# A change to a kernel

A Trainium2 kernel in Tile for eight cores. Each change is traced through the code before it is run; then its result is given, and at the end why.

## The inputs

From the reference program:

~~~python
kernel_name = 'mk_seq_preln_d1_jaxref_r4_b820ba'
~~~

The reference program's inputs, by name, type and shape, before any split over the cores:

~~~text
L0_attn_x: bfloat16 [4, 1024, 256]
L0_attn_wq: bfloat16 [256, 256]
L0_attn_bq: bfloat16 [256]
L0_attn_wk: bfloat16 [256, 256]
L0_attn_bk: bfloat16 [256]
L0_attn_wv: bfloat16 [256, 256]
L0_attn_bv: bfloat16 [256]
L0_attn_wo: bfloat16 [256, 256]
L0_attn_bo: bfloat16 [256]
L0_ffn_wqkv: bfloat16 [2, 256, 1536]
L0_ffn_q_scale: bfloat16 [2, 64]
L0_ffn_k_scale: bfloat16 [2, 64]
L0_ffn_wo: bfloat16 [2, 512, 256]
L0_ffn_ln_g: bfloat16 [2, 256]
L0_ffn_ln_b: bfloat16 [2, 256]
L0_ffn_w1: bfloat16 [2, 256, 1364]
L0_ffn_b1: bfloat16 [2, 1364]
L0_ffn_w2: bfloat16 [2, 682, 256]
L0_ffn_b2: bfloat16 [2, 256]
~~~

## The kernel

This version passes the check below. Lines that stand in the diff are not repeated here, as marked.

~~~python
import numpy as np
import ml_dtypes
import concourse.bass as bass
import concourse.tile as tile
from concourse import mybir
from concourse.libnrt import (
    PhysicalAddress,
    get_dma_mask_from_physical,
    logical_to_physical_core_id,
)
F32 = mybir.dt.float32
BF = mybir.dt.bfloat16
AF = mybir.ActivationFunctionType
OP = mybir.AluOpType
# ... lines 15 to 21 stand in the diff
    return {
        "L0_attn_x": (("core_a", "core_b"), None, None),
        "L0_attn_wq": (None, hb),
        "L0_attn_wk": (None, hb),
        "L0_attn_wv": (None, hb),
        "L0_attn_bq": (hb,),
        "L0_attn_bk": (hb,),
        "L0_attn_bv": (hb,),
    }
def _bf(a):
    return np.ascontiguousarray(a.astype(np.float32)).astype(ml_dtypes.bfloat16)
def _consts():
    p = np.arange(128)
    ident = np.eye(128)
    ones = np.full((128, 128), 1.0 / 256.0)
    blk = (p[:, None] // 32 == np.arange(4)[None, :]).astype(np.float64)
    one_col = np.ones((128, 128))
    key, qry = p[:, None], p[None, :]
    mask = np.concatenate([np.where(key >= qry, 0.0, -1e9), np.where(key <= qry, 0.0, -1e9)], axis=1)
    fixed = np.concatenate([ident, ones, blk, one_col, mask], axis=1)
    half = np.arange(0, 64, 2, dtype=np.float64)
    inv_freq = 1.0 / 10000.0 ** (half / 64.0)
    t = np.arange(-128, 512, dtype=np.float64)
    ang = inv_freq[:, None] * t[None, :]
    base = (half + 0.4 * 64) / (1.4 * 64)
    sc = base[:, None] ** ((t[None, :] - 192.0) / 64.0)
    tab = np.stack(
# ... lines 49 to 56 stand in the diff
def _peer(arm, rank):
    base = arm.logical - arm.logical % 8
    phys = logical_to_physical_core_id(base + rank, arm.node_id_4, trn_type="TRN2")
    pa = PhysicalAddress.from_phys(phys)
    return pa, get_dma_mask_from_physical(arm.pa.phys, phys)
def kernel(tc, ins, outs):
    nc = tc.nc
    V, A, P, T, S = nc.vector, nc.scalar, nc.gpsimd, nc.tensor, nc.sync
    x, out = ins["L0_attn_x"], outs[0]
    c_fix, c_tab, c_hsel, c_hm = _consts()
    d_fix = nc.inline_tensor(c_fix, "c_fix")
    d_tab = nc.inline_tensor(c_tab, "c_tab")
    d_hsel = nc.inline_tensor(c_hsel, "c_hsel")
    d_hm = nc.inline_tensor(c_hm, "c_hm")
    pid = S.partition_id()
    par = S.snap(pid % 2)
    from contextlib import ExitStack
# ... lines 74 to 84 stand in the diff
        return ps1.tile(shape or [128, 512], dt, name="pm", tag="m")
# ... lines 86 to 100 stand in the diff
    for n in ("attn_bq", "attn_bk", "attn_bo", "ffn_q_scale", "ffn_k_scale", "ffn_ln_g", "ffn_ln_b", "ffn_b2", "ffn_b1"):
        ap = ins["L0_" + n]
        size = int(np.prod(ap.shape))
        src = ap[:] if len(ap.shape) == 1 else ap[:, :].flatten()
        (P if n in ("attn_bq", "attn_bk") else S).dma_start(out=vrow[0:1, cur : cur + size], in_=src.unsqueeze(0))
        voff[n] = cur
# ... lines 107 to 113 stand in the diff
    xo = cp.tile([128, 5, 256], BF, name="xo")
    S.dma_start(out=xo[:, 0, :], in_=x[0, bass.ds(par * 384, 128), :])
    S.dma_start(
        out=xo[:, 1:5, :], in_=x[0, bass.ds(par * 512, 512), :].rearrange("(w p) d -> p w d", p=128)
    )
    xrow = cp.tile([1, 256], BF, name="xrow")
    S.dma_start(out=xrow[:], in_=x[0, bass.ds(par * 383, 1), :])
    woa = cp.tile([128, 2, 256], BF, name="woa")
    S.dma_start(out=woa[:], in_=ins["L0_attn_wo"][:, :].rearrange("(c p) d -> p c d", p=128))
    wqkv = cp.tile([128, 2, 2, 1536], BF, name="wqkv")
    wo = cp.tile([128, 2, 4, 256], BF, name="wo")
    w1 = cp.tile([128, 2, 2, 1364], BF, name="w1")
    w2 = cp.tile([128, 2, 6, 256], BF, name="w2")
    tab = cp.tile([128, 4, 640], BF, name="tab")
    S.dma_start(out=tab[:], in_=d_tab[:, :, :])
    for l in range(2):
        S.dma_start(out=wqkv[:, l], in_=ins["L0_ffn_wqkv"][l].rearrange("(c p) d -> p c d", p=128))
        S.dma_start(out=w1[:, l], in_=ins["L0_ffn_w1"][l].rearrange("(c p) d -> p c d", p=128))
        S.dma_start(out=wo[:, l], in_=ins["L0_ffn_wo"][l].rearrange("(c p) d -> p c d", p=128))
        S.dma_start(
            out=w2[:, l, 0:5], in_=ins["L0_ffn_w2"][l, 0:640, :].rearrange("(c p) d -> p c d", p=128)
        )
        S.dma_start(out=w2[0:42, l, 5], in_=ins["L0_ffn_w2"][l, 640:682, :])
    def col(dst, off, width=128, start=True, stop=True):
        T.matmul(dst, lhsT=vrow[0:1, off : off + width], rhs=onec[0:1, 0:1], start=start, stop=stop)
    ca = cp.tile([128, 4], F32, name="ca")
    pc = pm([128, 4])
    col(pc[:, 0:1], voff["attn_bq"])
    col(pc[:, 1:2], voff["attn_bk"])
    col(pc[:, 2:3], voff["attn_bo"])
    col(pc[:, 3:4], voff["attn_bo"] + 128)
    V.tensor_copy(out=ca[:], in_=pc[:])
    eps = cp.tile([128, 1], F32, name="eps")
# ... lines 147 to 177 stand in the diff
            T.matmul(pk[:], lhsT=wa[:, 1, c, :], rhs=zt[:, c, sl], start=c == 0, stop=c == 1)
        A.activation(out=kT[:, sl], in_=pk[:], func=AF.Identity, bias=ca[:, 1:2])
        pqq = pq()
        for c in range(2):
# ... lines 182 to 188 stand in the diff
            w = b * 4 + i
            for c in range(2):
                T.matmul(
                    pv[:, i, :], lhsT=zt[:, c, w * 128 : w * 128 + 128], rhs=wa[:, 2, c, :], start=c == 0, stop=c == 1
                )
        V.tensor_tensor(
            out=va[:, b * 4 : b * 4 + 4, :, 0:16],
            in0=pv[:].rearrange("p w (h d) -> p w h d", d=16),
            in1=bvb[:].rearrange("p (h d) -> p h d", d=16).unsqueeze(1).to_broadcast([128, 4, 8, 16]),
# ... lines 198 to 217 stand in the diff
                    channel_multiplier=-1,
                )
            for h in range(8):
                T.matmul(
                    po[:, h, :], lhsT=pe[:, h, :], rhs=va[:, kb, h, :], start=zero, stop=kb == kbs[-1],
                    skip_group_check=True,
                )
                zero = False
        rc = wk2.tile([128, 8], F32, name="rc")
        V.reciprocal(out=rc[:], in_=po[:, :, 16])
        on = wk2.tile([128, 8, 16], BF, name="on")
        V.tensor_tensor(
            out=on[:], in0=po[:, :, 0:16], in1=rc[:].unsqueeze(2).to_broadcast([128, 8, 16]), op=OP.mult
        )
        op_ = pm([128, 128], BF)
# ... lines 233 to 271 stand in the diff
                T.matmul(
                    pc[:, 2 * i + ab : 2 * i + ab + 1],
                    lhsT=qsx[0:1, i, l, ab].rearrange("p h d -> p (h d)"),
                    rhs=onec[0:1, 0:1], start=True, stop=True,
                )
        for i, n in enumerate(("ffn_ln_g", "ffn_ln_b", "ffn_b2")):
            for c in range(2):
                col(pc[:, 4 + 2 * i + c : 5 + 2 * i + c], voff[n] + l * 256 + c * 128)
        cl = cp.tile([128, 10], F32, name=f"cl{l}")
        V.tensor_copy(out=cl[:], in_=pc[:])
        lb = cp.tile([128, 2], BF, name=f"lb{l}")
        V.tensor_copy(out=lb[:], in_=cl[:, 6:8])
        pb = pm([128, 12])
        for i in range(12):
            o = (i // 6) * HID + (i % 6) * 128
            w = 128 if i % 6 < 5 else 42
            col(pb[0:w, i : i + 1], voff["ffn_b1"] + l * 1364 + o, w, True, False)
            for c in range(2):
                T.matmul(
                    pb[0:w, i : i + 1], lhsT=w1[:, l, c, o : o + w], rhs=lb[:, c : c + 1], start=False, stop=c == 1
                )
        b1 = cp.tile([128, 12], F32, name=f"b1{l}")
        for g in range(2):
            V.tensor_copy(out=b1[:, 6 * g : 6 * g + 5], in_=pb[:, 6 * g : 6 * g + 5])
            V.tensor_copy(out=b1[0:42, 6 * g + 5 : 6 * g + 6], in_=pb[0:42, 6 * g + 5 : 6 * g + 6])
        for c in range(2):
            V.tensor_scalar(out=w1[:, l, c, :], in0=w1[:, l, c, :], scalar1=cl[:, 4 + c : 5 + c], scalar2=None, op0=OP.mult)
        tcs = cp.tile([128, 2, 2, 640], BF, name=f"tc{l}")
        tss = cp.tile([128, 2, 2, 640], BF, name=f"ts{l}")
        for k in range(2):
            for ab in range(2):
                P.tensor_scalar(
                    out=tcs[:, ab, k, :], in0=tab[:, 2 * k, :], scalar1=cl[:, 2 * k + ab : 2 * k + ab + 1], scalar2=1.0,
                    op0=OP.mult, op1=OP.mult,
                )
                P.tensor_scalar(
                    out=tss[:, ab, k, :], in0=tab[:, 2 * k + 1, :], scalar1=cl[:, 2 * k + 1 - ab : 2 * k + 2 - ab],
                    scalar2=-1.0 if ab == 0 else 1.0, op0=OP.mult, op1=OP.mult,
                )
# ... lines 311 to 318 stand in the diff
        xc = wk2.tile([128, 2, n], BF, name="xc", tag=f"xc{n}")
        for c in range(2):
            V.tensor_tensor(out=xc[:, c, :], in0=src[c], in1=pmn[:], op=OP.subtract)
        sq = wk2.tile([128, 2, n], BF, name="lsq", tag=f"lsq{n}")
        V.tensor_tensor(out=sq[:], in0=xc[:], in1=xc[:], op=OP.mult)
        pvr = pm([128, n])
        for c in range(2):
            T.matmul(pvr[:], lhsT=ones, rhs=sq[:, c, :], start=c == 0, stop=c == 1)
        lr = wk2.tile([128, n], F32, name="lr", tag=f"lr{n}")
# ... lines 328 to 337 stand in the diff
                T.matmul(
# ... lines 339 to 364 stand in the diff
                pa, mask = _peer(arm, r ^ 1)
                n = 0
                for d, s_ in pairs:
# ... lines 368 to 558 stand in the diff
    ps = logical_to_physical_core_id(base + src, arm.node_id_4, trn_type="TRN2")
    pd = logical_to_physical_core_id(base + dst, arm.node_id_4, trn_type="TRN2")
    return bin(get_dma_mask_from_physical(ps, pd)).count("1")
~~~

## The check

Each version is built for the chip and then run in the instruction-level simulator with its race detector on. The run must end, and the outputs must be finite and agree with the reference within bounds. A version can fail by a data race, a semaphore race, a deadlock, NaN or inf, wrong values, a read of memory that it has not written, or a refusal by the build. The simulator fills memory that was never written with NaN and refuses most reads of bytes that still belong to an earlier tile. Tile gives a tile its slot at its first write; tiles of one tag take their slots in the order in which the code first writes them, while other ready work may be reordered; a deadlock over slots is found when the kernel is built. The race detector takes semaphore waits and drains, with what follows from them, as order. Queue order serves between TensorE's matmuls and transposes, except in the row-tile case below; on another engine it does not order a compute instruction's write after an earlier compute instruction's read, whatever the distance. It also counts as data races, when nothing orders them, two engines on one PSUM bank and 32-partition quadrant, reads included; two matmuls from different row tiles of one tiling mode into one bank and quadrant; and two Pool instructions in which different Q7 cores both read or both write the same 16 partitions, the cores being counted from each operand's start partition. A wait on an engine's compute instruction covers its earlier compute instructions. Most reads of SBUF or PSUM bytes last written under another tensor's name are refused, padding included.

## Change 1, to the kernel above

~~~diff
--- before.py
+++ after.py
@@ -15,7 +15,8 @@
 POOL = mybir.EngineType.Pool
 GROUPS = [list(range(8))]
 HID = 682
-NT = 641
+C0 = 32
+NT = C0 + 640
 LN2 = float(np.log(2.0))
 def input_shard_spec():
     hb = "hbm"
@@ -49,8 +50,7 @@
         [np.cos(ang) * sc * 8.0, np.sin(ang) * sc * 8.0, np.cos(ang) / sc, np.sin(ang) / sc], axis=1
     )
     tab = np.tile(tab, (4, 1, 1))
-    hsel = np.zeros((128, 8))
-    hsel[p, p // 16] = 1.0
+    hsel = np.stack([p % 32 < 16, p % 32 >= 16], axis=1)
     hm = np.zeros((8, 128, 1))
     hm[1::2] = 1.0
     return _bf(fixed), _bf(tab), hsel.astype(np.float32), hm.astype(np.float32)
@@ -74,11 +74,14 @@
     es = ExitStack()
     cp = es.enter_context(tc.sbuf_pool(name="const", bufs=1))
     wk2 = es.enter_context(tc.sbuf_pool(name="work", bufs=2))
-    wk3 = es.enter_context(tc.sbuf_pool(name="work3", bufs=3))
-    ps2 = es.enter_context(tc.psum_pool(name="ps2", bufs=2))
+    wk4 = es.enter_context(tc.sbuf_pool(name="work4", bufs=4))
+    psS = es.enter_context(tc.psum_pool(name="psS", bufs=1))
     ps1 = es.enter_context(tc.psum_pool(name="ps1", bufs=2))
-    def pS():
-        return ps2.tile([128, 2, 512], F32, name="pS", tag="S")
+    sp = psS.tile([128, 4, 2, 256], F32, name="sp")
+    turn = [0]
+    def half():
+        turn[0] ^= 1
+        return sp[:, :, turn[0], :]
     def pq(shape=None, dt=F32):
         return ps1.tile(shape or [128, 512], dt, name="pq", tag="q")
     def pm(shape=None, dt=F32):
@@ -86,15 +89,15 @@
     A.preload_act_table_set("natural_log_exp_and_others")
     xt = cp.tile([128, 8, 256], BF, name="xt")
     xv = x[0].rearrange("(w p) d -> p w d", p=128)
-    for j in range(4):
-        S.dma_start(out=xt[:, 2 * j : 2 * j + 2, :], in_=xv[:, 2 * j : 2 * j + 2, :])
     fix = cp.tile([128, 644], BF, name="fix")
-    S.dma_start(out=fix[:], in_=d_fix[:, :])
     ident, ones, blk, onec = fix[:, 0:128], fix[:, 128:256], fix[:, 256:260], fix[:, 260:388]
     maskt = fix[:, 388:644]
     wa = cp.tile([128, 3, 2, 128], BF, name="wa")
+    for j in range(4):
+        S.dma_start(out=xt[:, 2 * j : 2 * j + 2, :], in_=xv[:, 2 * j : 2 * j + 2, :])
+    A.dma_start(out=fix[:], in_=d_fix[:, :])
     for i, n in enumerate(("wq", "wk", "wv")):
-        P.dma_start(out=wa[:, i], in_=ins["L0_attn_" + n][:, :].rearrange("(c p) d -> p c d", p=128))
+        A.dma_start(out=wa[:, i], in_=ins["L0_attn_" + n][:, :].rearrange("(c p) d -> p c d", p=128))
     vrow = cp.tile([1, 5120], BF, name="vrow", tag="vg")
     voff = {}
     cur = 0
@@ -107,7 +110,7 @@
         cur += size
     bvb = cp.tile([128, 128], BF, name="bvb")
     P.dma_start(out=bvb[:], in_=ins["L0_attn_bv"][:].unsqueeze(0).to_broadcast([128, 128]))
-    hsel = cp.tile([128, 8], F32, name="hsel")
+    hsel = cp.tile([128, 2], F32, name="hsel")
     P.dma_start(out=hsel[:], in_=d_hsel[:, :])
     hm = cp.tile([128, 1], F32, name="hm")
     S.dma_start(out=hm[:], in_=d_hm[bass.ds(pid, 1), :, :].rearrange("o p f -> (o p) f"))
@@ -147,31 +150,33 @@
     V.memset(eps[:], 1e-5)
     rb = cp.tile([128, 1], F32, name="rb")
     V.memset(rb[:], 8.0 * LN2)
-    zt = cp.tile([128, 2, 1024], BF, name="zt")
-    for j in range(4):
-        mv = wk2.tile([128, 2, 2], F32, name="mv")
-        for i in range(2):
-            st = wk2.tile([128, 6], F32, name="st")
-            V.bn_stats(out=st[:], in_=xt[:, 2 * j + i, :])
-            V.bn_aggr(out=mv[:, i, :], in_=st[:])
-        rs = wk2.tile([128, 2], F32, name="rs")
-        A.activation(out=rs[:], in_=mv[:, :, 1], func=AF.Ln, bias=eps[:])
-        A.activation(out=rs[:], in_=rs[:], func=AF.Exp, scale=-0.5)
-        zp = pm([128, 2, 256], BF)
-        for i in range(2):
-            z = wk2.tile([128, 256], BF, name="z")
-            V.tensor_scalar(
-                out=z[:], in0=xt[:, 2 * j + i, :], scalar1=mv[:, i, 0:1], scalar2=rs[:, i : i + 1],
-                op0=OP.subtract, op1=OP.mult,
-            )
-            for c in range(2):
-                T.transpose(out=zp[:, c, i * 128 : i * 128 + 128], in_=z[:, c * 128 : c * 128 + 128], identity=ident)
-        V.tensor_copy(out=zt[:, :, j * 256 : j * 256 + 256], in_=zp[:])
-    kT = cp.tile([128, 1024], BF, name="kT", tag="kTs")
-    qv = cp.tile([128, 8, 1024], BF, name="qv", tag="big")
     va = cp.tile([128, 8, 8, 17], BF, name="va")
     P.memset(va[:], 1.0)
-    for b in range(2):
+    zt = cp.tile([128, 2, 1024], BF, name="zt")
+    kT = cp.tile([128, 1024], BF, name="kT")
+    qv = cp.tile([128, 2, 1024], BF, name="qv")
+    def prologue(b):
+        for j in (2 * b, 2 * b + 1):
+            mv = wk2.tile([128, 2, 2], F32, name="mv")
+            for i in range(2):
+                st = wk2.tile([128, 6], F32, name="st")
+                V.bn_stats(out=st[:], in_=xt[:, 2 * j + i, :])
+                V.bn_aggr(out=mv[:, i, :], in_=st[:])
+            rs = wk2.tile([128, 2], F32, name="rs")
+            A.activation(out=rs[:], in_=mv[:, :, 1], func=AF.Ln, bias=eps[:])
+            A.activation(out=rs[:], in_=rs[:], func=AF.Exp, scale=-0.5)
+            zp = pm([128, 2, 256], BF)
+            for i in range(2):
+                z = wk2.tile([128, 256], BF, name="z")
+                V.tensor_scalar(
+                    out=z[:], in0=xt[:, 2 * j + i, :], scalar1=mv[:, i, 0:1], scalar2=rs[:, i : i + 1],
+                    op0=OP.subtract, op1=OP.mult,
+                )
+                for c in range(2):
+                    T.transpose(
+                        out=zp[:, c, i * 128 : i * 128 + 128], in_=z[:, c * 128 : c * 128 + 128], identity=ident
+                    )
+            V.tensor_copy(out=zt[:, :, j * 256 : j * 256 + 256], in_=zp[:])
         sl = slice(b * 512, b * 512 + 512)
         pk = pq()
         for c in range(2):
@@ -182,7 +187,7 @@
             T.matmul(pqq[:], lhsT=wa[:, 0, c, :], rhs=zt[:, c, sl], start=c == 0, stop=c == 1)
         qt = wk2.tile([128, 512], BF, name="qt")
         V.tensor_scalar(out=qt[:], in0=pqq[:], scalar1=ca[:, 0:1], scalar2=0.25, op0=OP.add, op1=OP.mult)
-        for v in range(8):
+        for v in range(2):
             V.tensor_scalar(out=qv[:, v, sl], in0=qt[:], scalar1=hsel[:, v : v + 1], scalar2=None, op0=OP.mult)
         pv = pm([128, 4, 128])
         for i in range(4):
@@ -198,20 +203,21 @@
             op=OP.add,
         )
     ot_own = cp.tile([128, 1024], BF, name="ot_own")
-    for qi in range(8):
+    def attend_a(qi):
         po = pq([128, 8, 17])
         qs_ = slice(qi * 128, qi * 128 + 128)
         kbs = [qi] + list(range(qi))
         zero = True
         for kb in kbs:
-            s = pS()
-            for j in range(2):
-                T.matmul(
-                    s[:, j, :].rearrange("p (v q) -> p v q", v=4),
-                    lhsT=kT[:, kb * 128 : kb * 128 + 128], rhs=qv[:, 4 * j : 4 * j + 4, qs_], start=True, stop=True,
-                )
-            pe = wk3.tile([128, 8, 128], BF, name="pe")
-            A.activation(out=pe[:], in_=s[:].rearrange("p j (v q) -> p (j v) q", v=4), func=AF.Exp)
+            s = half()
+            for t in range(4):
+                rows = slice(32 * t, 32 * t + 32)
+                T.matmul(
+                    s[:, t, :].rearrange("p (e q) -> p e q", e=2), lhsT=kT[rows, kb * 128 : kb * 128 + 128],
+                    rhs=qv[rows, :, qs_], start=True, stop=True, tile_position=(32 * t, 0), skip_group_check=True,
+                )
+            pe = wk4.tile([128, 8, 128], BF, name="pe", tag="pex")
+            A.activation(out=pe[:].rearrange("p (t e) q -> p t (e q)", t=4), in_=s, func=AF.Exp)
             if kb == qi:
                 P.affine_select(
                     out=pe[:], in_=pe[:], pattern=[[0, 8], [1, 128]], compare_op=OP.is_ge, fill=0.0, base=0,
@@ -233,39 +239,55 @@
         T.transpose(out=op_[:], in_=on[:].rearrange("p h d -> p (h d)"), identity=ident)
         V.tensor_copy(out=ot_own[:, qs_], in_=op_[:])
     ot = cp.tile([128, 2, NT], BF, name="ot")
-    P.memset(ot[:], 0.0)
-    with tc.collective(replica_groups=GROUPS, shared_outs=[ot[:]], sems=1, alternate_barrier_sems=True) as cc:
-        (sem,) = cc.sems
-        for arm in tc.SwitchCoreId([POOL]):
-            r = arm.logical % 8
-            h = r % 2
-            own = {0: (slice(129, 641), slice(0, 512)), 1: (slice(0, 641), slice(383, 1024))}
-            n = 0
-            for dst in (r, r ^ 1):
-                pa, mask = _peer(arm, dst)
-                d, s_ = own[dst % 2]
-                cc.remote_dma(
-                    ot[:, h, d], ot_own[:, s_], remote_sem=sem, pid=pa.pnc, routing_id=pa.rid, dma_engine_mask=mask
-                )
-                back = _peer_mask(arm, dst, r)
-                n += back
-            cc.wait_inc(sem, n, acquire=[ot[:]])
+    P.memset(ot[:, :, 0 : C0 + 128], 0.0)
+    def exchange_a(piece):
+        w = 4 - piece
+        here = slice(C0 + 128 * w, C0 + 128 * w + 128)
+        shared = [ot[:, :, here]]
+        if piece == 0:
+            shared.append(ot[:, :, C0 : C0 + 128])
+        if piece == 1:
+            shared.append(ot[:, :, 0:C0])
+        with tc.collective(replica_groups=GROUPS, shared_outs=shared, sems=1, alternate_barrier_sems=True) as cc:
+            (sem,) = cc.sems
+            for arm in tc.SwitchCoreId([POOL]):
+                r = arm.logical % 8
+                h = r % 2
+                def parts(dst):
+                    g = w - 1 + 4 * (dst % 2)
+                    out_ = [(here, slice(128 * g, 128 * g + 128))]
+                    if piece == 0 and dst % 2:
+                        out_.append((slice(C0, C0 + 128), slice(384, 512)))
+                    if piece == 1 and dst % 2:
+                        out_.append((slice(0, C0), slice(384 - C0, 384)))
+                    return out_
+                n = 0
+                for dst in (r ^ 1, r):
+                    pa, mask = _peer(arm, dst)
+                    for d, s_ in parts(dst):
+                        cc.remote_dma(
+                            ot[:, h, d], ot_own[:, s_], remote_sem=sem, pid=pa.pnc, routing_id=pa.rid,
+                            dma_engine_mask=mask,
+                        )
+                    n += _peer_mask(arm, dst, r) * len(parts(r))
+                cc.wait_inc(sem, n, acquire=shared)
     lc = []
     qsx = cp.tile([1, 2, 2, 2, 4, 32], BF, name="qsx")
-    for i, n in enumerate(("ffn_q_scale", "ffn_k_scale")):
-        P.tensor_copy(
-            out=qsx[:, i].rearrange("p l a h d -> p (l a) h d"),
-            in_=vrow[0:1, voff[n] : voff[n] + 128].rearrange("p (g d) -> p g d", d=32).unsqueeze(2).to_broadcast([1, 4, 4, 32]),
-        )
     wp = cp.tile([128, 2, 2, 4, 2, 4, 32], BF, name="wp")
-    for l in range(2):
+    def layer_constants(l):
+        if l == 0:
+            for i, n in enumerate(("ffn_q_scale", "ffn_k_scale")):
+                P.tensor_copy(
+                    out=qsx[:, i].rearrange("p l a h d -> p (l a) h d"),
+                    in_=vrow[0:1, voff[n] : voff[n] + 128].rearrange("p (g d) -> p g d", d=32)
+                    .unsqueeze(2).to_broadcast([1, 4, 4, 32]),
+                )
         for c in range(2):
             for ab in range(2):
                 V.tensor_copy(
                     out=wp[:, l, c, :, ab],
                     in_=wqkv[:, l, c, 0:1024].rearrange("p (g h a d) -> p g h a d", g=4, h=4, a=2)[:, :, :, ab, :],
                 )
-    for l in range(2):
         pc = pm([128, 10])
         for i, n in enumerate(("ffn_q_scale", "ffn_k_scale")):
             for ab in range(2):
@@ -311,8 +333,7 @@
         lc.append((cl, b1, tcs, tss))
     x1 = cp.tile([128, 2, NT], BF, name="x1")
     u0 = cp.tile([128, 2, NT], BF, name="u0")
-    spans = [(0, 129)] + [(129 + 128 * i, 128) for i in range(4)]
-    def lnorm(src, dst, t0, n, tag):
+    def lnorm(src, dst, n):
         pmn = pm([128, n])
         for c in range(2):
             T.matmul(pmn[:], lhsT=ones, rhs=src[c], start=c == 0, stop=c == 1)
@@ -328,10 +349,9 @@
         A.activation(out=lr[:], in_=pvr[:], func=AF.Ln, bias=eps[:])
         lr2 = wk2.tile([128, n], BF, name="lr2", tag=f"lr2{n}")
         A.activation(out=lr2[:], in_=lr[:], func=AF.Exp, scale=-0.5)
-        V.tensor_tensor(
-            out=dst[:, :, t0 : t0 + n], in0=xc[:], in1=lr2[:].unsqueeze(1).to_broadcast([128, 2, n]), op=OP.mult
-        )
-    for wi, (t0, n) in enumerate(spans):
+        V.tensor_tensor(out=dst, in0=xc[:], in1=lr2[:].unsqueeze(1).to_broadcast([128, 2, n]), op=OP.mult)
+    def join_a(w):
+        t0, n = (C0 - 1, 129) if w == 0 else (C0 + 128 * w, 128)
         py = pq([128, 2, n])
         for c in range(2):
             for k in range(2):
@@ -339,26 +359,34 @@
                     py[:, c, :], lhsT=woa[:, k, c * 128 : c * 128 + 128], rhs=ot[:, k, t0 : t0 + n],
                     start=k == 0, stop=False,
                 )
-            if wi == 0:
+            if w == 0:
                 T.matmul(py[:, c, 0:1], lhsT=xrow[0:1, c * 128 : c * 128 + 128], rhs=onec[0:1, 0:1], start=False, stop=False)
                 T.matmul(py[:, c, 1:129], lhsT=xo[:, 0, c * 128 : c * 128 + 128], rhs=ident, start=False, stop=True)
             else:
-                T.matmul(py[:, c, :], lhsT=xo[:, wi, c * 128 : c * 128 + 128], rhs=ident, start=False, stop=True)
-            A.activation(out=x1[:, c, t0 : t0 + n], in_=py[:, c, :], func=AF.Identity, bias=ca[:, 2 + c : 3 + c])
-        lnorm([x1[:, c, t0 : t0 + n] for c in range(2)], u0, t0, n, "a")
-    V.tensor_scalar(out=u0[:, :, 0:129], in0=u0[:, :, 0:129], scalar1=hm[:], scalar2=None, op0=OP.mult)
+                T.matmul(py[:, c, :], lhsT=xo[:, w, c * 128 : c * 128 + 128], rhs=ident, start=False, stop=True)
+            V.tensor_scalar(
+                out=x1[:, c, t0 : t0 + n], in0=py[:, c, :], scalar1=ca[:, 2 + c : 3 + c], scalar2=None, op0=OP.add
+            )
+        lnorm([x1[:, c, t0 : t0 + n] for c in range(2)], u0[:, :, t0 : t0 + n], n)
+        if w == 0:
+            V.tensor_scalar(
+                out=u0[:, :, t0 : t0 + n], in0=u0[:, :, t0 : t0 + n], scalar1=hm[:], scalar2=None, op0=OP.mult
+            )
     vb = []
     for i in range(5):
         t = cp.tile([128, 8, 65], BF, name=f"vb{i}")
-        P.memset(t[:], 1.0)
+        P.memset(t[:, :, 64:65], 1.0)
         if i == 0:
             P.tensor_scalar(out=t[:, :, 64], in0=t[:, :, 64], scalar1=hm[:], scalar2=1.0, op0=OP.mult, op1=OP.mult)
         vb.append(t)
     xout = cp.tile([128, 4, 256], BF, name="xout")
+    gath = cp.tile([128, 8, 4, 256], BF, name="gath")
     def sh(u, t0, n):
         return [u[:, 0, t0 : t0 + n], u[:, 1, t0 - 1 : t0 - 1 + n]]
     def pair_send(pairs):
-        with tc.collective(replica_groups=GROUPS, shared_outs=[d for d, _ in pairs], sems=1, alternate_barrier_sems=True) as cc:
+        with tc.collective(
+            replica_groups=GROUPS, shared_outs=[d for d, _ in pairs], sems=1, alternate_barrier_sems=True
+        ) as cc:
             (sem,) = cc.sems
             for arm in tc.SwitchCoreId([POOL]):
                 r = arm.logical % 8
@@ -368,191 +396,256 @@
                     cc.remote_dma(d, s_, remote_sem=sem, pid=pa.pnc, routing_id=pa.rid, dma_engine_mask=mask)
                     n += _peer_mask(arm, r ^ 1, r)
                 cc.wait_inc(sem, n, acquire=[d for d, _ in pairs])
-    u = u0
-    for l in range(2):
+    kr = [None] * 5
+    uns = [cp.tile([128, 2, NT], BF, name=f"ua{l}") for l in range(2)]
+    def project(l, u, w):
         cl, b1, tcs, tss = lc[l]
-        un = cp.tile([128, 2, NT], BF, name=f"ua{l}")
-        kr = [None] * 5
-        for w in range(5):
-            t0 = 1 + 128 * w
-            k0 = 1 if w == 0 else 0
-            h = sh(u, t0, 128)
-            qs_sb = wk2.tile([128, 2, 2, 2, 128], BF, name="qs_sb")
-            for k in range(k0, 2):
-                pt = pq([128, 2, 2, 128])
+        t0 = C0 + 128 * w
+        k0 = 1 if w == 0 else 0
+        h = sh(u, t0, 128)
+        qs_sb = wk2.tile([128, 2, 2, 2, 128], BF, name="qs_sb")
+        for k in range(k0, 2):
+            pt = pm([128, 2, 2, 128])
+            for ab in range(2):
+                for hg in range(2):
+                    for c in range(2):
+                        lt = wp[:, l, c, 2 * k + hg, ab].rearrange("p h d -> p (h d)")
+                        T.matmul(pt[:, ab, hg, :], lhsT=lt, rhs=h[c], start=c == 0, stop=c == 1)
+            A.copy(out=qs_sb[:, :, k], in_=pt[:])
+        ks = slice(k0, 2)
+        sq = wk2.tile([128, 2, 2, 2, 128], BF, name="sq")
+        V.tensor_tensor(out=sq[:, :, ks], in0=qs_sb[:, :, ks], in1=qs_sb[:, :, ks], op=OP.mult)
+        pss = pm([128, 2, 2, 4])
+        for k in range(k0, 2):
+            for hg in range(2):
                 for ab in range(2):
-                    for hg in range(2):
-                        for c in range(2):
-                            lt = wp[:, l, c, 2 * k + hg, ab].rearrange("p h d -> p (h d)")
-                            T.matmul(pt[:, ab, hg, :], lhsT=lt, rhs=h[c], start=c == 0, stop=c == 1)
-                A.copy(out=qs_sb[:, :, k], in_=pt[:])
-            ks = slice(k0, 2)
-            sq = wk2.tile([128, 2, 2, 2, 128], BF, name="sq")
-            V.tensor_tensor(out=sq[:, :, ks], in0=qs_sb[:, :, ks], in1=qs_sb[:, :, ks], op=OP.mult)
-            pss = pm([128, 2, 2, 4])
-            for k in range(k0, 2):
-                for hg in range(2):
-                    for ab in range(2):
-                        T.matmul(pss[:, k, hg, :], lhsT=sq[:, ab, k, hg, :], rhs=blk, start=ab == 0, stop=ab == 1)
-            rr = wk2.tile([128, 2, 2, 4], F32, name="rr")
-            V.tensor_scalar(out=rr[:, ks], in0=pss[:, ks], scalar1=1e-24, scalar2=None, op0=OP.max)
-            A.activation(out=rr[:, ks], in_=rr[:, ks], func=AF.Ln, scale=65536.0)
-            rbf = wk2.tile([128, 2, 2, 4, 32], BF, name="rbf")
-            A.activation(out=rbf[:, ks].rearrange("p k g h d -> p (k g h) d"), in_=rr[:, ks].rearrange("p k g h -> p (k g h)").unsqueeze(2).to_broadcast([128, 8 * (2 - k0), 32]), func=AF.Exp, scale=-0.5, bias=rb[:])
-            prb = pm([128, 2, 2, 128], BF)
-            for k in range(k0, 2):
-                for hg in range(2):
-                    T.transpose(
-                        out=prb[:, k, hg, :], in_=rbf[:, k, hg].rearrange("p h d -> p (h d)"), identity=ident
+                    T.matmul(pss[:, k, hg, :], lhsT=sq[:, ab, k, hg, :], rhs=blk, start=ab == 0, stop=ab == 1)
+        rr = wk2.tile([128, 2, 2, 4], F32, name="rr")
+        V.tensor_scalar(out=rr[:, ks], in0=pss[:, ks], scalar1=1e-24, scalar2=None, op0=OP.max)
+        A.activation(out=rr[:, ks], in_=rr[:, ks], func=AF.Ln, scale=65536.0)
+        rbf = wk2.tile([128, 2, 2, 4, 32], BF, name="rbf")
+        A.activation(
+            out=rbf[:, ks].rearrange("p k g h d -> p (k g h) d"),
+            in_=rr[:, ks].rearrange("p k g h -> p (k g h)").unsqueeze(2).to_broadcast([128, 8 * (2 - k0), 32]),
+            func=AF.Exp, scale=-0.5, bias=rb[:],
+        )
+        prb = pm([128, 2, 2, 128], BF)
+        for k in range(k0, 2):
+            for hg in range(2):
+                T.transpose(out=prb[:, k, hg, :], in_=rbf[:, k, hg].rearrange("p h d -> p (h d)"), identity=ident)
+        qn = wk2.tile([128, 2, 2, 2, 128], BF, name="qn")
+        t1 = wk2.tile([128, 2, 2, 2, 128], BF, name="t1")
+        t2 = wk2.tile([128, 2, 2, 2, 128], BF, name="t2", tag="sq")
+        qr = wk4.tile([128, 2, 2, 2, 128], BF, name="qr")
+        ts_ = slice(128 * w, 128 * w + 128)
+        nk = 2 - k0
+        for ab in range(2):
+            V.tensor_tensor(out=qn[:, ab, ks], in0=qs_sb[:, ab, ks], in1=prb[:, ks], op=OP.mult)
+        for ab in range(2):
+            V.tensor_tensor(
+                out=t1[:, ab, ks], in0=qn[:, ab, ks],
+                in1=tcs[:, ab, ks, ts_].unsqueeze(2).to_broadcast([128, nk, 2, 128]), op=OP.mult,
+            )
+            V.tensor_tensor(
+                out=t2[:, ab, ks], in0=qn[:, 1 - ab, ks],
+                in1=tss[:, ab, ks, ts_].unsqueeze(2).to_broadcast([128, nk, 2, 128]), op=OP.mult,
+            )
+        V.tensor_tensor(out=qr[:, :, ks], in0=t1[:, :, ks], in1=t2[:, :, ks], op=OP.add)
+        kr[w] = qr
+        pvv = pm()
+        for c in range(2):
+            T.matmul(pvv[:], lhsT=h[c], rhs=wqkv[:, l, c, 1024:1536], start=c == 0, stop=c == 1)
+        A.copy(out=vb[w][:, :, 0:64], in_=pvv[:].rearrange("p (h d) -> p h d", d=64))
+    def attend_b(l, u, w):
+        un = uns[l]
+        t0 = C0 + 128 * w
+        qr = kr[w]
+        on = wk2.tile([128, 8, 64], BF, name="onb")
+        for g in range(2):
+            s = half()
+            for b in range(2):
+                for ab in range(2):
+                    for hp in range(4):
+                        rows = slice(32 * hp, 32 * hp + 32)
+                        T.matmul(
+                            s[:, hp, 128 * b : 128 * b + 128], lhsT=kr[w - 1 + b][rows, ab, 1, g, :],
+                            rhs=qr[rows, ab, 0, g, :], start=ab == 0 and b == 0, stop=False,
+                            tile_position=(32 * hp, 0), skip_group_check=True,
+                        )
+            for hp in range(4):
+                T.matmul(s[:, hp, :], lhsT=ident, rhs=maskt, start=False, stop=True, skip_group_check=True)
+            pex = wk4.tile([128, 4, 2, 128], BF, name="pex")
+            A.activation(out=pex[:].rearrange("p h b i -> p h (b i)"), in_=s, func=AF.Exp)
+            po = pq([128, 4, 65])
+            for hp in range(4):
+                for b in range(2):
+                    T.matmul(
+                        po[:, hp, :], lhsT=pex[:, hp, b, :], rhs=vb[w - 1 + b][:, 4 * g + hp, :],
+                        start=b == 0, stop=b == 1,
                     )
-            qn = wk2.tile([128, 2, 2, 2, 128], BF, name="qn")
-            t1 = wk2.tile([128, 2, 2, 2, 128], BF, name="t1")
-            t2 = wk2.tile([128, 2, 2, 2, 128], BF, name="t2")
-            qr = wk3.tile([128, 2, 2, 2, 128], BF, name="qr", tag="qr")
-            ts_ = slice(128 * w, 128 * w + 128)
-            for ab in range(2):
-                V.tensor_tensor(out=qn[:, ab, ks], in0=qs_sb[:, ab, ks], in1=prb[:, ks], op=OP.mult)
-            for ab in range(2):
-                nk = 2 - k0
-                V.tensor_tensor(
-                    out=t1[:, ab, ks], in0=qn[:, ab, ks],
-                    in1=tcs[:, ab, ks, ts_].unsqueeze(2).to_broadcast([128, nk, 2, 128]), op=OP.mult,
-                )
-                V.tensor_tensor(
-                    out=t2[:, ab, ks], in0=qn[:, 1 - ab, ks],
-                    in1=tss[:, ab, ks, ts_].unsqueeze(2).to_broadcast([128, nk, 2, 128]), op=OP.mult,
-                )
-                V.tensor_tensor(out=qr[:, ab, ks], in0=t1[:, ab, ks], in1=t2[:, ab, ks], op=OP.add)
-            kr[w] = qr
-            pvv = pm()
-            for c in range(2):
-                T.matmul(pvv[:], lhsT=h[c], rhs=wqkv[:, l, c, 1024:1536], start=c == 0, stop=c == 1)
-            A.copy(out=vb[w][:, :, 0:64], in_=pvv[:].rearrange("p (h d) -> p h d", d=64))
-            if w == 0:
-                continue
-            pex = wk2.tile([128, 4, 2, 2, 128], BF, name="pex")
-            for hh in range(2):
-                s = pS()
-                sv = s[:].rearrange("p j (g b i) -> p j g b i", g=2, b=2)
-                for g in range(2):
-                    for b in range(2):
-                        for j in range(2):
-                            hp = 2 * hh + j
-                            rows = slice(32 * hp, 32 * hp + 32)
-                            for ab in range(2):
-                                T.matmul(
-                                    sv[:, j, g, b, :], lhsT=kr[w - 1 + b][rows, ab, 1, g, :],
-                                    rhs=qr[rows, ab, 0, g, :], start=ab == 0 and g == 0 and b == 0, stop=False,
-                                    tile_position=(32 * hp, 0), skip_group_check=True,
-                                )
-                for j in range(2):
-                    T.matmul(
-                        s[:, j, :].rearrange("p (g m) -> p g m", g=2), lhsT=ident,
-                        rhs=maskt.unsqueeze(1).to_broadcast([128, 2, 256]), start=False, stop=True, skip_group_check=True,
-                    )
-                A.activation(
-                    out=pex[:, 2 * hh : 2 * hh + 2].rearrange("p j g b i -> p j (g b i)"), in_=s[:], func=AF.Exp
-                )
-            on = wk2.tile([128, 8, 64], BF, name="onb")
-            for g in range(2):
-                po = pq([128, 4, 65])
-                for hp in range(4):
-                    for b in range(2):
-                        T.matmul(
-                            po[:, hp, :], lhsT=pex[:, hp, g, b, :], rhs=vb[w - 1 + b][:, 4 * g + hp, :],
-                            start=b == 0, stop=b == 1,
-                        )
-                rc = wk2.tile([128, 4], F32, name="rcb")
-                V.reciprocal(out=rc[:], in_=po[:, :, 64])
-                V.tensor_tensor(
-                    out=on[:, 4 * g : 4 * g + 4, :], in0=po[:, :, 0:64],
-                    in1=rc[:].unsqueeze(2).to_broadcast([128, 4, 64]), op=OP.mult,
-                )
-            pot = pm([128, 4, 128], BF)
-            onf = on[:].rearrange("p h d -> p (h d)")
-            for c in range(4):
-                T.transpose(out=pot[:, c, :], in_=onf[:, c * 128 : c * 128 + 128], identity=ident)
-            oT = wk2.tile([128, 4, 128], BF, name="oT")
-            A.copy(out=oT[:], in_=pot[:])
-            py = pm([128, 2, 128])
-            for c in range(2):
-                for k in range(4):
-                    T.matmul(
-                        py[:, c, :], lhsT=wo[:, l, k, c * 128 : c * 128 + 128], rhs=oT[:, k, :], start=k == 0, stop=k == 3
-                    )
-            V.tensor_tensor(out=un[:, :, t0 : t0 + 128], in0=py[:], in1=u[:, :, t0 : t0 + 128], op=OP.add)
+            rc = wk2.tile([128, 4], F32, name="rcb")
+            V.reciprocal(out=rc[:], in_=po[:, :, 64])
+            V.tensor_tensor(
+                out=on[:, 4 * g : 4 * g + 4, :], in0=po[:, :, 0:64],
+                in1=rc[:].unsqueeze(2).to_broadcast([128, 4, 64]), op=OP.mult,
+            )
+        pot = pq([128, 4, 128], BF)
+        onf = on[:].rearrange("p h d -> p (h d)")
+        for c in range(4):
+            T.transpose(out=pot[:, c, :], in_=onf[:, c * 128 : c * 128 + 128], identity=ident)
+        oT = wk2.tile([128, 4, 128], BF, name="oT")
+        A.copy(out=oT[:], in_=pot[:])
+        py = pq([128, 2, 128])
+        for c in range(2):
+            for k in range(4):
+                T.matmul(
+                    py[:, c, :], lhsT=wo[:, l, k, c * 128 : c * 128 + 128], rhs=oT[:, k, :], start=k == 0, stop=k == 3
+                )
+        V.tensor_tensor(out=un[:, :, t0 : t0 + 128], in0=py[:], in1=u[:, :, t0 : t0 + 128], op=OP.add)
+    def send_shift(l):
         rx = cp.tile([128, 32], BF, name=f"rx{l}")
-        pair_send([(rx[:], un[:, 1, NT - 32 : NT])])
-        V.tensor_scalar(out=un[:, 1, 128:129], in0=rx[:, 31:32], scalar1=hm[:], scalar2=None, op0=OP.mult)
-        hn = cp.tile([128, 2, 512], BF, name=f"hn{l}", tag="hn")
-        for w in range(4):
-            lnorm(sh(un, 129 + 128 * w, 128), hn, 128 * w, 128, "b")
-        if l == 1:
-            sres = cp.tile([128, 2, 512], BF, name="sres", tag="kTs")
-            for c in range(2):
-                V.scalar_tensor_tensor(
-                    out=sres[:, c, :], in0=un[:, c, 129:641], scalar=cl[:, 8 + c : 9 + c], in1=x1[:, c, 129:641],
-                    op0=OP.add, op1=OP.add,
-                )
-        gt = cp.tile([128, 6, 512], BF, name=f"gt{l}", tag="vg")
+        pair_send([(rx[:], uns[l][:, 1, NT - 32 : NT])])
+        V.tensor_scalar(
+            out=uns[l][:, 1, C0 + 127 : C0 + 128], in0=rx[:, 31:32], scalar1=hm[:], scalar2=None, op0=OP.mult
+        )
+    hn = [cp.tile([128, 2, 512], BF, name=f"hn{l}", tag="hn") for l in range(2)]
+    gt = [None, None]
+    u2 = cp.tile([128, 2, NT], BF, name="u2")
+    sres = cp.tile([128, 2, 512], BF, name="sres")
+    def ffn_norm(l, hf):
+        lnorm(sh(uns[l], C0 + 128 + 256 * hf, 256), hn[l][:, :, 256 * hf : 256 * hf + 256], 256)
+    def ffn_gate(l, hf):
+        cl, b1, _, _ = lc[l]
+        own = slice(256 * hf, 256 * hf + 256)
+        if gt[l] is None:
+            gt[l] = cp.tile([128, 6, 512], BF, name=f"gt{l}", tag="vg")
         for i in range(6):
             n = 128 if i < 5 else 42
-            pab = pS()
-            for g in range(2):
+            pab = sp[:, i % 4]
+            for g in (1, 0):
                 o = g * HID + i * 128
                 for c in range(2):
-                    T.matmul(pab[0:n, g, :], lhsT=w1[:, l, c, o : o + n], rhs=hn[:, c, :], start=c == 0, stop=c == 1)
-            ge = wk2.tile([128, 512], BF, name="ge")
+                    T.matmul(
+                        pab[0:n, g, :], lhsT=w1[:, l, c, o : o + n], rhs=hn[l][:, c, own], start=g == 1 and c == 0,
+                        stop=c == 1, skip_group_check=True,
+                    )
+            ge = wk2.tile([128, 256], BF, name="ge")
             A.activation(out=ge[0:n, :], in_=pab[0:n, 1, :], func=AF.Gelu, bias=b1[0:n, 6 + i : 7 + i])
             V.scalar_tensor_tensor(
-                out=gt[0:n, i, :], in0=pab[0:n, 0, :], scalar=b1[0:n, i : i + 1], in1=ge[0:n, :], op0=OP.add, op1=OP.mult
-            )
-        if l == 0:
-            u2 = cp.tile([128, 2, NT], BF, name="u2")
-            for c in range(2):
-                py = pq()
-                for i in range(6):
-                    n = 128 if i < 5 else 42
-                    T.matmul(
-                        py[:], lhsT=w2[0:n, l, i, c * 128 : c * 128 + 128], rhs=gt[0:n, i, :], start=i == 0, stop=i == 5
-                    )
-                V.scalar_tensor_tensor(
-                    out=u2[:, c, 129:641], in0=py[:], scalar=cl[:, 8 + c : 9 + c], in1=un[:, c, 129:641],
-                    op0=OP.add, op1=OP.add,
-                )
-            rh = [cp.tile([128, 129], BF, name=f"rh{c}") for c in range(2)]
-            pair_send([(rh[c][:], u2[:, c, 512:641]) for c in range(2)])
-            for c in range(2):
-                V.tensor_scalar(out=u2[:, c, 0:129], in0=rh[c][:], scalar1=hm[:], scalar2=None, op0=OP.mult)
-            u = u2
-        else:
-            for w in range(4):
-                py = pq([128, 256])
-                for i in range(6):
-                    n = 128 if i < 5 else 42
-                    T.matmul(
-                        py[:], lhsT=gt[0:n, i, w * 128 : w * 128 + 128], rhs=w2[0:n, l, i, :], start=i == 0, stop=i == 5
-                    )
-                    if i == 0:
-                        for c in range(2):
-                            T.matmul(
-                                py[:, c * 128 : c * 128 + 128], lhsT=sres[:, c, w * 128 : w * 128 + 128], rhs=ident,
-                                start=False, stop=False, skip_group_check=True,
-                            )
-                A.copy(out=xout[:, w, :], in_=py[:])
-    gath = cp.tile([128, 8, 4, 256], BF, name="gath", tag="big")
+                out=gt[l][0:n, i, own], in0=pab[0:n, 0, :], scalar=b1[0:n, i : i + 1], in1=ge[0:n, :],
+                op0=OP.add, op1=OP.mult,
+            )
+    def ffn_out0(hf):
+        own = slice(256 * hf, 256 * hf + 256)
+        loc = slice(C0 + 128 + 256 * hf, C0 + 384 + 256 * hf)
+        for c in range(2):
+            py = pq([128, 256])
+            for i in range(6):
+                n = 128 if i < 5 else 42
+                T.matmul(
+                    py[:], lhsT=w2[0:n, 0, i, c * 128 : c * 128 + 128], rhs=gt[0][0:n, i, own], start=i == 0, stop=i == 5
+                )
+            V.scalar_tensor_tensor(
+                out=u2[:, c, loc], in0=py[:], scalar=lc[0][0][:, 8 + c : 9 + c], in1=uns[0][:, c, loc],
+                op0=OP.add, op1=OP.add,
+            )
+    def final_residual():
+        for c in range(2):
+            V.scalar_tensor_tensor(
+                out=sres[:, c, :], in0=uns[1][:, c, C0 + 128 : NT], scalar=lc[1][0][:, 8 + c : 9 + c],
+                in1=x1[:, c, C0 + 128 : NT], op0=OP.add, op1=OP.add,
+            )
+    def ffn_out1(hf):
+        for w in (2 * hf, 2 * hf + 1):
+            py = pq([128, 256])
+            for i in range(6):
+                n = 128 if i < 5 else 42
+                T.matmul(
+                    py[:], lhsT=gt[1][0:n, i, w * 128 : w * 128 + 128], rhs=w2[0:n, 1, i, :], start=i == 0, stop=i == 5
+                )
+                if i == 0:
+                    for c in range(2):
+                        T.matmul(
+                            py[:, c * 128 : c * 128 + 128], lhsT=sres[:, c, w * 128 : w * 128 + 128], rhs=ident,
+                            start=False, stop=False, skip_group_check=True,
+                        )
+            A.copy(out=xout[:, w, :], in_=py[:])
+    ov = out[:, :, :].rearrange("b (h w p) d -> p (b h) w d", h=2, p=128)
+    def gather(hf):
+        ws = slice(2 * hf, 2 * hf + 2)
+        with tc.collective(
+            replica_groups=GROUPS, shared_outs=[gath[:, :, ws]], sems=1, alternate_barrier_sems=True
+        ) as cc:
+            (sem,) = cc.sems
+            for arm in tc.SwitchCoreId([POOL]):
+                r = arm.logical % 8
+                pa, mask = _peer(arm, 0)
+                cc.remote_dma(gath[:, r, ws], xout[:, ws], remote_sem=sem, pid=pa.pnc, routing_id=pa.rid, dma_engine_mask=mask)
+                if r == 0:
+                    cc.wait_inc(sem, sum(_peer_mask(arm, q, 0) for q in range(8)), acquire=[gath[:, :, ws]])
+        for w, eng in ((2 * hf, S), (2 * hf + 1, A)):
+            eng.dma_start(out=ov[:, :, w], in_=gath[:, :, w])
+    prologue(0)
+    attend_a(3)
+    prologue(1)
+    layer_constants(0)
+    attend_a(7)
+    exchange_a(0)
+    attend_a(6)
+    attend_a(2)
+    exchange_a(1)
+    join_a(4)
+    join_a(3)
+    attend_a(5)
+    attend_a(1)
+    exchange_a(2)
+    join_a(0)
+    project(0, u0, 4)
+    join_a(2)
+    project(0, u0, 3)
+    attend_a(4)
+    attend_a(0)
+    exchange_a(3)
+    attend_b(0, u0, 4)
+    send_shift(0)
+    project(0, u0, 2)
+    join_a(1)
+    attend_b(0, u0, 3)
+    project(0, u0, 1)
+    attend_b(0, u0, 2)
+    project(0, u0, 0)
     P.memset(gath[:], 0.0)
-    with tc.collective(replica_groups=GROUPS, shared_outs=[gath[:]], sems=1, alternate_barrier_sems=True) as cc:
-        (sem,) = cc.sems
-        for arm in tc.SwitchCoreId([POOL]):
-            r = arm.logical % 8
-            pa, mask = _peer(arm, 0)
-            cc.remote_dma(gath[:, r], xout[:], remote_sem=sem, pid=pa.pnc, routing_id=pa.rid, dma_engine_mask=mask)
-            if r == 0:
-                cc.wait_inc(sem, sum(_peer_mask(arm, q, 0) for q in range(8)), acquire=[gath[:]])
-    S.dma_start(
-        out=out[:, :, :].rearrange("b (h w p) d -> p (b h) w d", h=2, p=128), in_=gath[:]
-    )
+    layer_constants(1)
+    ffn_norm(0, 1)
+    attend_b(0, u0, 1)
+    ffn_norm(0, 0)
+    ffn_gate(0, 1)
+    ffn_out0(1)
+    rh = cp.tile([128, 2, 160], BF, name="rh")
+    pair_send([(rh[:, c, :], u2[:, c, NT - 160 : NT]) for c in range(2)])
+    ffn_gate(0, 0)
+    A.preload_act_table_set("natural_log_exp_and_others")
+    project(1, u2, 4)
+    ffn_out0(0)
+    V.tensor_scalar(out=u2[:, :, 0 : C0 + 128], in0=rh[:], scalar1=hm[:], scalar2=None, op0=OP.mult)
+    project(1, u2, 3)
+    attend_b(1, u2, 4)
+    send_shift(1)
+    project(1, u2, 2)
+    attend_b(1, u2, 3)
+    project(1, u2, 1)
+    attend_b(1, u2, 2)
+    project(1, u2, 0)
+    ffn_norm(1, 1)
+    attend_b(1, u2, 1)
+    ffn_norm(1, 0)
+    final_residual()
+    ffn_gate(1, 1)
+    ffn_out1(1)
+    gather(1)
+    ffn_gate(1, 0)
+    ffn_out1(0)
+    gather(0)
     es.close()
 def _peer_mask(arm, src, dst):
     base = arm.logical - arm.logical % 8
~~~

### Trace

1. Hunks in order.
 - Constants: `C0 = 32`, `NT = 672`; `hsel` becomes [128, 2].
 - Pools: `work4` (4 bufs), `psS` with one tile `sp` [128,4,2,256] F32; `half()` alternates halves; tags q and m stay at 2 bufs.
 - Loads move to the A queue; `prologue(b)` wraps norm, k, q and v; `qv` becomes [128,2,1024].
 - `attend_a(qi)` uses four row-tiled matmuls, with `pe` on tag `pex`.
 - `exchange_a(piece)`: four collectives over slices of `ot`.
 - `layer_constants(l)` and `join_a(w)` become functions, `lnorm` becomes `lnorm(src, dst, n)`; the `vb` memset shrinks to column 64.
 - `project`, `attend_b`, `send_shift`, `ffn_norm`, `ffn_gate`, `ffn_out0`, `ffn_out1`, `gather` are split out; a new call list sets the order.

2. PSUM space. `sp` is 4·2·256·4 = 8192 B per partition, four banks. Tags q and m take two banks each. Four plus four is eight, which is exactly what a partition has.

3. Do the row tiles of `attend_a` collide? Row tile t writes `s[:, t, :]`, which is bank t, half `turn`. t = 0 goes to bank 0 and t = 3 to bank 3, so no two row tiles share a bank within a call. In the next call, row tile t meets bank t again. `attend_b` keeps the same pairing through `s[:, hp, :]`; its mask matmul uses all rows, not another row tile of the 32-row mode.

4. Can ACT read half 0 of a bank while TensorE writes half 1? The two halves share each bank, and the Trainium skill's PSUM page says disjoint columns of one bank and quadrant still collide. Both halves belong to the one tensor `sp`, and Tile serializes any same-bank pair of two engines within a tensor. The exp and the next matmuls therefore get a wait.

5. Written bits in `attend_b`: `start=ab == 0 and b == 0` clears bank hp on all quadrants. Then b=0, ab=1 adds; b=1, ab=0 finds clear bits and overwrites; b=1, ab=1 adds; the mask adds over 256 columns. The clearing also hits the other half, whose group is already stopped and consumed by step 4. In `ffn_gate`, g=1, c=0 starts; g=0, c=0 overwrites on clear bits. For i = 5 (42 outputs), quadrants 0 and 1 are cleared, and reads are limited to `0:n`. This holds.

6. Head mapping: `p % 32 < 16` with row tile t gives head 2t + e, and `pe` is viewed as `(t e)`. That equals the old `p // 16`.

7. Exchange counts and sources. Piece 0: w = 4, columns 544..671, g = 3 or 7; both `attend_a(3)` and `attend_a(7)` precede it. Odd destinations also receive `ot_own` 384..511 into columns 32..159. Piece 1: g = 2 or 6, plus 352..383 into 0..31. Piece 3: w = 1, g = 0 or 4. Each receiver counts both senders times `len(parts(r))`, which matches what `r` and `r ^ 1` send. The even core's halo comes from the `ot` memset over 0..159.

8. Slots. `vg`: `vrow` is last read in `layer_constants(1)`, called before `ffn_gate(0, 1)`; `gt[1]` first appears after `ffn_out0(0)`. `qr` with four bufs: the fifth tile, `project(0, u0, 0)`, needs the slot of `kr[4]`, whose last reader `attend_b(0, u0, 4)` is earlier. `hn[1]` follows `ffn_gate(0, 0)`. No cycle appears.

9. Who writes each column of `u0` before its read? `join_a(w)` writes `t0 = C0 + 128 * w`, 128 wide:
 - w=4: 544..671
 - w=3: 416..543
 - w=2: 288..415
 - w=1: 160..287
 - w=0: 31..159

 `project` reads through `sh`, whose second entry is `u[:, 1, t0 - 1 : t0 - 1 + n]`, one column to the left.
 - `project(0, u0, 4)`: t0 = 544, reads 543..670 of channel half 1; `join_a(4)` and `join_a(3)` precede it.
 - `project(0, u0, 3)`: t0 = 416, reads 415; `join_a(2)` stands just before it.
 - `project(0, u0, 2)`: t0 = 288, reads 287..414. Column 287 belongs to `join_a(1)`.

10. Is `join_a(1)` earlier than that? The list reads `send_shift(0)`, `project(0, u0, 2)`, `join_a(1)`. It is later. No other line writes `u0`: it has no memset in the printed lines, and the hm scaling touches only 31..159. So `T.matmul(pt[:, ab, hg, :], lhsT=lt, rhs=h[c], ...)` with c=1 reads `u0[:, 1, 287]` before any write, on all 128 partitions. The `pvv` matmul takes the same column as `lhsT`.

11. Could scheduling rescue it? Dependencies follow the traced order, so the later write in `join_a(1)` becomes a write after that read and is held behind it. The read is early on every schedule. `u0` is in a one-buffer pool under its own name, so no earlier contents stand in its slot.

12. Remaining places, briefly. `project(0, u0, 1)` (159..) follows both `join_a(0)` and `join_a(1)`. Layer 1: `project(1, u2, 3)` reads 415 from `ffn_out0(0)`, which precedes it; `project(1, u2, 2)` reads 287 from the same call; `project(1, u2, 1)` reads 159 from the `rh` copy. `rh` sends 512..671, within the 416..671 that `ffn_out0(1)` has written. `ffn_norm(0, 1)` reads column 415, written by `attend_b(0, u0, 3)` before it. `ffn_norm(l, 0)` reads 159 from `send_shift`. The gathers use separate slices of a memset `gath`. Only one place is out of order.

13. Weighing. Races and slots close by steps 3 to 8. The read of `u0[:, 1, 287]` in `project(0, u0, 2)` is certain and comes before later results. The memory was never written, so it holds NaN fill. The expected failure is the unwritten read itself.

Verdict before the run: it reads memory that it has not written, or goes out of bounds (chance of passing: 4 in 100).

### Result

The version read memory that it had not written, or went out of bounds.

~~~text
concourse.bass_interp.WorkerFailure: Worker process crashed during simulation: 1 (exit code 1), 2 (exit code 1), 4 (exit code 1), 5 (exit code 1), 6 (exit code 1), 7 (exit code 1), 8 (exit code 1)
Worker 1 raised RuntimeError: Attempt to read data for sbuf tensor u0_185 (id: 33) accessed memory that's partially uninitialized
(The other workers' errors are in this exception's `raised`, and on stderr.)
~~~

## Trying a fix

Steps 9 to 11 already found this fault: `u0_185` in the message is the tile `u0`, "partially uninitialized" because `project(0, u0, 2)` takes column 287 before `join_a(1)` writes it. The message prints no column. The repair must put that join first; the others already precede their projections.

~~~diff
--- before.py
+++ after.py
@@ -609,6 +609,6 @@
     attend_b(0, u0, 4)
     send_shift(0)
+    join_a(1)
     project(0, u0, 2)
-    join_a(1)
     attend_b(0, u0, 3)
     project(0, u0, 1)
~~~

With the two calls exchanged, columns 160 to 287 of `u0` are written before `project(0, u0, 2)` reads 287 to 415. `join_a(1)` needs columns 160 to 287 of `ot`, which `exchange_a(3)` delivers earlier in the list. No tile or byte is added, and tag m only changes the order of its first writes. The remaining risk is a fault in a later stage that the early stop hid, such as a race around the collectives. Chance of passing: 88 in 100.

The patched version passed the check.

The pass confirms that the early read of `u0` was the fault and that no other fault the check can see was hidden behind it; the patched version was not run on a chip. The patch cures the fault: the read now finds written data. It gives up having `project(0, u0, 2)` ahead of the join that waits for `exchange_a(3)`. No other printed call needs the same mend.

## Why change 1 failed

The rule, that bytes must be written before they are read, comes from the check. Before the change the loop over `spans` filled all of `u0` before the first projection, so the left shift in `sh` always found its column written.

A chip would be harmed: the code itself shows the projection taking whatever stood in that column as the shifted features of the window's first token, so the result would be wrong. Not run on a chip.

The trace in hindsight. Steps 9 and 10 decided it, and step 11 rightly adds that scheduling cannot rescue the read.

One side step is false. Step 12 says that the column 415 which `ffn_norm(0, 1)` reads is "written by `attend_b(0, u0, 3)` before it". `attend_b(0, u0, 3)` has t0 = 416 and writes 416..543 of `uns[0]`; column 415 is the last of the 288..415 that `attend_b(0, u0, 2)` writes. That call also stands before `ffn_norm(0, 1)` in the list, so the step's conclusion holds.

The patched version's pass settles the doubts on slots and bank sharing for the simulator.

To carry over. When a loop over windows is split into calls in a new order, list for each call the columns it reads, a one-column left shift included, and check that every call that writes one of them comes earlier, the one that writes the neighbouring window's last column included.
